# A raw Bass kernel for a ShuffleNet-style unit: grouped 1x1 conv, depthwise 3x3, grouped 1x1 conv, folded batch norms and residual ReLU, pipelined over five engines

A Trainium2 kernel in raw Bass, reviewed for correctness before it was run.

## The reference

~~~python
import numpy as np
import jax
import jax.numpy as jnp
def _softmax(x, axis=-1):
    return jax.nn.softmax(x, axis=axis)
def _gelu(x):
    return jax.nn.gelu(x, approximate=True)
def _silu(x):
    return jax.nn.silu(x)
def _sigmoid(x):
    return jax.nn.sigmoid(x)
def _layernorm(x, axis=-1, eps=1e-5):
    m = jnp.mean(x, axis=axis, keepdims=True)
    v = jnp.var(x, axis=axis, keepdims=True)
    return (x - m) / jnp.sqrt(v + eps)
def _scatter_add(tgt, idx, src, axis=0):
    return tgt.at[idx].add(src)
def _segment_sum(src, seg, n):
    return jax.ops.segment_sum(src, seg, n)
kernel_name = 'mk_conv_seq_d1_conv_nhwc512_499dba'
def setup_inputs(seed: int = 0):
    np.random.seed(seed)
    _w = jnp.asarray
    def _rec_inputs():
        import jax
        import jax.numpy as jnp
        _gk = jax.random.key(seed)
        x = -8.268e-05 + 0.9999 * jax.random.normal(jax.random.fold_in(_gk, 1), (32, 56, 56, 512), jnp.float32)
        return x
    x = _rec_inputs()
    def _L0_conv_setup():
        import jax, jax.numpy as jnp
        import numpy as np
        EPS = 0.001
        G = 8
        def bn(x, gamma, beta, mean, var):
            return gamma * (x - mean) * jax.lax.rsqrt(var + EPS) + beta
        def group_conv1x1(x, w, b):
            n, h, wd, c = x.shape
            g = w.shape[0]
            xg = x.reshape(n, h, wd, g, c // g)
            y = jnp.einsum('nhwgc,gcd->nhwgd', xg, w)
            return y.reshape(n, h, wd, -1) + b
        def channel_shuffle(x, g):
            n, h, w, c = x.shape
            return x.reshape(n, h, w, g, c // g).transpose(0, 1, 2, 4, 3).reshape(n, h, w, c)
        def depthwise3x3(x, w, b):
            c = x.shape[-1]
            y = jax.lax.conv_general_dilated(x, w, window_strides=(1, 1), padding='SAME', dimension_numbers=('NHWC', 'HWIO', 'NHWC'), feature_group_count=c)
            return y + b
        key = jax.random.key(seed)
        ks = jax.random.split(key, 4)
        N, H, W, C = (32, 56, 56, 512)
        B = C // 4
        d = {'x': jax.random.normal(ks[0], (N, H, W, C), jnp.float32), 'w1': jax.random.normal(ks[1], (G, C // G, B // G), jnp.float32) * 0.05, 'b1': jnp.zeros((B,), jnp.float32), 'dw_w': jax.random.normal(ks[2], (3, 3, 1, B), jnp.float32) * 0.05, 'dw_b': jnp.zeros((B,), jnp.float32), 'w2': jax.random.normal(ks[3], (G, B // G, C // G), jnp.float32) * 0.05, 'b2': jnp.zeros((C,), jnp.float32)}
        for i, ch in [(1, B), (2, B), (3, B), (4, C)]:
            d[f'bn{i}_g'] = jnp.ones((ch,), jnp.float32)
            d[f'bn{i}_b'] = jnp.zeros((ch,), jnp.float32)
            d[f'bn{i}_m'] = jnp.zeros((ch,), jnp.float32)
            d[f'bn{i}_v'] = jnp.ones((ch,), jnp.float32)
        return d
    _L0_conv_all = _L0_conv_setup()
    _L0_conv_in = {k: v for k, v in _L0_conv_all.items() if k in ('w1', 'b1', 'bn1_g', 'bn1_b', 'bn1_m', 'bn1_v', 'dw_w', 'dw_b', 'bn2_g', 'bn2_b', 'bn2_m', 'bn2_v', 'bn3_g', 'bn3_b', 'bn3_m', 'bn3_v', 'w2', 'b2', 'bn4_g', 'bn4_b', 'bn4_m', 'bn4_v', )}
    del _L0_conv_all
    return {
        "x": x,
        "L0_conv_w1": _L0_conv_in["w1"],
        "L0_conv_b1": _L0_conv_in["b1"],
        "L0_conv_bn1_g": _L0_conv_in["bn1_g"],
        "L0_conv_bn1_b": _L0_conv_in["bn1_b"],
        "L0_conv_bn1_m": _L0_conv_in["bn1_m"],
        "L0_conv_bn1_v": _L0_conv_in["bn1_v"],
        "L0_conv_dw_w": _L0_conv_in["dw_w"],
        "L0_conv_dw_b": _L0_conv_in["dw_b"],
        "L0_conv_bn2_g": _L0_conv_in["bn2_g"],
        "L0_conv_bn2_b": _L0_conv_in["bn2_b"],
        "L0_conv_bn2_m": _L0_conv_in["bn2_m"],
        "L0_conv_bn2_v": _L0_conv_in["bn2_v"],
        "L0_conv_bn3_g": _L0_conv_in["bn3_g"],
        "L0_conv_bn3_b": _L0_conv_in["bn3_b"],
        "L0_conv_bn3_m": _L0_conv_in["bn3_m"],
        "L0_conv_bn3_v": _L0_conv_in["bn3_v"],
        "L0_conv_w2": _L0_conv_in["w2"],
        "L0_conv_b2": _L0_conv_in["b2"],
        "L0_conv_bn4_g": _L0_conv_in["bn4_g"],
        "L0_conv_bn4_b": _L0_conv_in["bn4_b"],
        "L0_conv_bn4_m": _L0_conv_in["bn4_m"],
        "L0_conv_bn4_v": _L0_conv_in["bn4_v"],
    }
def reference(x, L0_conv_w1, L0_conv_b1, L0_conv_bn1_g, L0_conv_bn1_b, L0_conv_bn1_m, L0_conv_bn1_v, L0_conv_dw_w, L0_conv_dw_b, L0_conv_bn2_g, L0_conv_bn2_b, L0_conv_bn2_m, L0_conv_bn2_v, L0_conv_bn3_g, L0_conv_bn3_b, L0_conv_bn3_m, L0_conv_bn3_v, L0_conv_w2, L0_conv_b2, L0_conv_bn4_g, L0_conv_bn4_b, L0_conv_bn4_m, L0_conv_bn4_v):
    import jax
    import jax.numpy as jnp
    def _L0_conv_ref(x, w1, b1, bn1_g, bn1_b, bn1_m, bn1_v, dw_w, dw_b, bn2_g, bn2_b, bn2_m, bn2_v, bn3_g, bn3_b, bn3_m, bn3_v, w2, b2, bn4_g, bn4_b, bn4_m, bn4_v):
        import jax, jax.numpy as jnp
        import numpy as np
        EPS = 0.001
        G = 8
        def bn(x, gamma, beta, mean, var):
            return gamma * (x - mean) * jax.lax.rsqrt(var + EPS) + beta
        def group_conv1x1(x, w, b):
            n, h, wd, c = x.shape
            g = w.shape[0]
            xg = x.reshape(n, h, wd, g, c // g)
            y = jnp.einsum('nhwgc,gcd->nhwgd', xg, w)
            return y.reshape(n, h, wd, -1) + b
        def channel_shuffle(x, g):
            n, h, w, c = x.shape
            return x.reshape(n, h, w, g, c // g).transpose(0, 1, 2, 4, 3).reshape(n, h, w, c)
        def depthwise3x3(x, w, b):
            c = x.shape[-1]
            y = jax.lax.conv_general_dilated(x, w, window_strides=(1, 1), padding='SAME', dimension_numbers=('NHWC', 'HWIO', 'NHWC'), feature_group_count=c)
            return y + b
        h = group_conv1x1(x, w1, b1)
        h = jax.nn.relu(bn(h, bn1_g, bn1_b, bn1_m, bn1_v))
        h = channel_shuffle(h, G)
        h = bn(depthwise3x3(h, dw_w, dw_b), bn2_g, bn2_b, bn2_m, bn2_v)
        h = bn(h, bn3_g, bn3_b, bn3_m, bn3_v)
        h = bn(group_conv1x1(h, w2, b2), bn4_g, bn4_b, bn4_m, bn4_v)
        return jax.nn.relu(x + h)
    def _gn(v, G=32, eps=1e-5):
        B_, H_, W_, C_ = v.shape
        g = v.reshape(B_, H_, W_, G, C_ // G)
        m = jnp.mean(g, axis=(1, 2, 4), keepdims=True)
        s = jnp.var(g, axis=(1, 2, 4), keepdims=True)
        return ((g - m) / jnp.sqrt(s + eps)).reshape(v.shape)
    def _ln_c(v, eps=1e-6):
        m = jnp.mean(v, axis=-1, keepdims=True)
        s = jnp.var(v, axis=-1, keepdims=True)
        return (v - m) / jnp.sqrt(s + eps)
    def _ln_t(v, eps=1e-5):
        m = jnp.mean(v, axis=-1, keepdims=True)
        s = jnp.var(v, axis=-1, keepdims=True)
        return (v - m) / jnp.sqrt(s + eps)
    def _to_tokens(v):
        B_, H_, W_, C_ = v.shape
        return v.reshape(B_, H_ * W_, C_)
    def _from_tokens(t, like):
        return t.reshape(like.shape)
    x = _L0_conv_ref(x, L0_conv_w1, L0_conv_b1, L0_conv_bn1_g, L0_conv_bn1_b, L0_conv_bn1_m, L0_conv_bn1_v, L0_conv_dw_w, L0_conv_dw_b, L0_conv_bn2_g, L0_conv_bn2_b, L0_conv_bn2_m, L0_conv_bn2_v, L0_conv_bn3_g, L0_conv_bn3_b, L0_conv_bn3_m, L0_conv_bn3_v, L0_conv_w2, L0_conv_b2, L0_conv_bn4_g, L0_conv_bn4_b, L0_conv_bn4_m, L0_conv_bn4_v)
    return x
_drawn_inputs = setup_inputs
def setup_inputs(seed=0):
    import zlib
    import numpy as np
    out = dict(_drawn_inputs(seed))
    spreads = {'L0_conv_b1': (0.0, 0.8),
     'L0_conv_bn1_g': (1.0, 0.6),
     'L0_conv_bn1_b': (0.0, 0.8),
     'L0_conv_bn1_m': (0.0, 0.8),
     'L0_conv_bn1_v': (1.0, 0.6),
     'L0_conv_dw_b': (0.0, 0.373),
     'L0_conv_bn2_g': (1.0, 0.6),
     'L0_conv_bn2_b': (0.0, 0.349),
     'L0_conv_bn2_m': (0.0, 0.349),
     'L0_conv_bn2_v': (1.0, 0.6),
     'L0_conv_bn3_g': (1.0, 0.6),
     'L0_conv_bn3_b': (0.0, 0.461),
     'L0_conv_bn3_m': (0.0, 0.344),
     'L0_conv_bn3_v': (1.0, 0.6),
     'L0_conv_b2': (0.0, 0.1),
     'L0_conv_bn4_g': (1.0, 0.577),
     'L0_conv_bn4_b': (0.0, 0.1),
     'L0_conv_bn4_m': (0.0, 0.1),
     'L0_conv_bn4_v': (1.0, 0.6)}
    factors = {'L0_conv_w1': 6.776, 'L0_conv_dw_w': 5.215}
    for name, (base, spread) in spreads.items():
        noise = np.random.default_rng([zlib.crc32(name.encode()), seed]).standard_normal(out[name].shape)
        drawn = base * np.exp(spread * noise) if base else spread * noise
        out[name] = jnp.asarray(drawn.astype(out[name].dtype))
    for name, factor in factors.items():
        out[name] = (out[name] * factor).astype(out[name].dtype)
    return out
~~~

## The kernel

A first version; none has passed the check yet.

The kernel streams 112 chunks of 896 pixels through a seven-slot ring. PE transposes x and does both grouped convolutions plus two depthwise taps, DVE does the other seven taps and seeds the output banks with x plus bias, and ACT evacuates PSUM with the ReLUs. All batch norms are folded at setup into weights, a scale and bias for the first ReLU, and one output bias row. The channel shuffle is absorbed by permuting the middle parameters and the rows of `w2_sb`. Hand-written semaphores order the engines, and the second convolution runs three chunks behind the first so that the stages overlap.

~~~python
import concourse.bass as bass
from concourse import mybir
from contextlib import ExitStack
FP32 = mybir.dt.float32
ALU = mybir.AluOpType
ACT = mybir.ActivationFunctionType
P = 128
N_IMG, H, W, C = 32, 56, 56, 512
GROUPS = 8
B = C // 4
KC = C // P
CIN, MID = C // GROUPS, B // GROUPS
EPS = 1e-3
TILES = 7
CHUNK = TILES * P
HALF_ROWS = CHUNK // W // 2
HALF = HALF_ROWS * W
HALVES_PER_IMAGE = H // HALF_ROWS
RING = 7
LOOPS = N_IMG * H * W // CHUNK // RING
LAG = 3
AHEAD = 3
T_BANKS, OUT_BANKS = 2, 3
PE_TAPS = [(-1, 0), (1, 0)]
DVE_TAPS = [(dr, dc) for dc in (-1, 1) for dr in (0, -1, 1)] + [(0, 0)]
TAP0 = 0
DW_B, G2, B2, M2, V2, G3, B3, M3, V3, C1_B, G1, B1, M1, V1 = range(9, 23)
N_PAR = 23
O_B, O_G4, O_B4, O_M4, O_V4 = range(5)
def tap_column(dr, dc):
    return TAP0 + 3 * (dr + 1) + dc + 1
def region(q, dr, dc):
    r0 = 1 if q == 0 and dr == -1 else 0
    r1 = HALF_ROWS - 1 if q == HALVES_PER_IMAGE - 1 and dr == 1 else HALF_ROWS
    return r0, r1, max(0, -dc), W - max(0, dc)
def build(nc, x, w1, w2, par_mid, par_out, out):
    x_c = x.rearrange("(t p) c -> p t c", p=P)
    out_c = out.rearrange("(t p) c -> p t c", p=P)
    ctx = ExitStack()
    with ctx:
        def sb(name, shape):
            return ctx.enter_context(nc.sbuf_tensor(name, shape, FP32))
        def pb(name):
            return ctx.enter_context(nc.psum_tensor(name, [P, 512], FP32))
        def sem(name):
            return ctx.enter_context(nc.semaphore(name))
        x_sb = sb("x_sb", [P, RING, TILES, C])
        xT = sb("xT", [P, KC, CHUNK])
        r_sb = sb("r_sb", [P, RING * CHUNK])
        s_sb = sb("s_sb", [P, RING * CHUNK])
        w1_sb = sb("w1_sb", [P, KC, 2 * MID])
        w2_sb = sb("w2_sb", [P, C])
        par = sb("par", [P, N_PAR])
        po = sb("po", [P, 5, C])
        bias_sb = sb("bias_sb", [P, C])
        ident = sb("ident", [P, P])
        diag = sb("diag", [P, len(PE_TAPS), P])
        beta_b = sb("beta_b", [P, P])
        tmp = sb("tmp", [P, 16])
        newton = sb("newton", [P, C])
        sq_in, sq_out = sb("sq_in", [P, 3 + C]), sb("sq_out", [P, 3 + C])
        t_ps = [pb(f"t_ps{i}") for i in range(T_BANKS)]
        o_ps = [pb(f"o_ps{i}") for i in range(OUT_BANKS)]
        c_ps = pb("c_ps")
        d_ps = [pb(f"d_ps{i}") for i in range(2)]
        loaded = [sem(f"loaded{i}") for i in range(RING)]
        stored = [sem(f"stored{i}") for i in range(RING)]
        params_in = sem("params_in")
        zeroed = sem("zeroed")
        ident_done = sem("ident_done")
        sqrt_in, sqrt_done = sem("sqrt_in"), sem("sqrt_done")
        prep = sem("prep")
        weights_ready = sem("weights_ready")
        beta_done = sem("beta_done")
        banks_written = sem("banks_written")
        setup_done = sem("setup_done")
        t_done = sem("t_done")
        xt_ready = sem("xt_ready")
        c1_done = sem("c1_done")
        r_ready = sem("r_ready")
        taps_done = sem("taps_done")
        dchain = sem("dchain")
        s_ready = sem("s_ready")
        seeded = sem("seeded")
        c2_done = sem("c2_done")
        out_ready = sem("out_ready")
        block = ctx.enter_context(nc.Block())
        def wait(eng, s, count):
            if not (isinstance(count, int) and count <= 0):
                eng.wait_ge(s, count)
        def out_bank(i, t):
            return (TILES * (i % RING) + t) % OUT_BANKS
        def before_in_bank(i, t):
            return next(d for d in range(1, 2 * OUT_BANKS)
                        if out_bank(i + (t - d) // TILES, (t - d) % TILES) == out_bank(i, t))
        def steps(eng, step):
            for i in range(RING):
                step(0, i)
            with eng.Fori(1, LOOPS) as loop:
                for i in range(RING):
                    step(loop, i)
            for i in range(LAG):
                step(LOOPS, i)
        def chunk_exists(loop, i, lag):
            return not isinstance(loop, int) or 0 <= RING * loop + i - lag < RING * LOOPS
        @block.sync
        def _(sp):
            sp.dma_start(par[:, :], par_mid).then_inc(params_in, 16)
            for k in range(5):
                sp.dma_start(po[:, k, :], par_out[k:k + 1, :].broadcast_to([P, C])).then_inc(params_in, 16)
            sp.wait_ge(zeroed, 2)
            w1_g = w1.rearrange("(k e) c m -> e c k m", e=2)
            for e in range(2):
                sp.dma_start(w1_sb[e * CIN:(e + 1) * CIN, :, e * MID:(e + 1) * MID], w1_g[e]).then_inc(params_in, 16)
            for j in range(MID):
                sp.dma_start(w2_sb[j:j + MID * (GROUPS - 1) + 1:MID, CIN * (j // 2):CIN * (j // 2 + 1)],
                             w2[j // 2, GROUPS * (j % 2):GROUPS * (j % 2 + 1), :]).then_inc(params_in, 16)
            def load(loop, i):
                g = loop * RING + i
                sp.dma_start(x_sb[:, i % RING], x_c[:, bass.ds(g * TILES, TILES), :]).then_inc(loaded[i % RING], 16)
            for i in range(RING - 1):
                load(0, i)
            def step(loop, i):
                if chunk_exists(loop, i, LAG):
                    g = loop * RING + i - LAG
                    sp.wait_ge(out_ready, (g + 1) * TILES)
                    slot = (i - LAG) % RING
                    sp.dma_start(out_c[:, bass.ds(g * TILES, TILES), :], x_sb[:, slot]).then_inc(stored[slot], 16)
                if chunk_exists(loop, i, -AHEAD) and not (isinstance(loop, int) and RING * loop + i + AHEAD < RING - 1):
                    ahead = i + AHEAD
                    slot = ahead % RING
                    g = loop * RING + ahead
                    wait(sp, stored[slot], 16 * (loop + ahead // RING))
                    sp.dma_start(x_sb[:, slot], x_c[:, bass.ds(g * TILES, TILES), :]).then_inc(loaded[slot], 16)
            for i in range(RING):
                step(0, i)
            with sp.Fori(1, LOOPS - 1) as loop:
                for i in range(RING):
                    step(loop, i)
            for i in range(RING + LAG):
                step(LOOPS - 1 + i // RING, i % RING)
            for slot in range(RING):
                sp.wait_ge(stored[slot], 16 * LOOPS)
        @block.gpsimd
        def _(pool):
            pool.memset(w1_sb[:, :, :], 0.0).then_inc(zeroed, 1)
            pool.memset(w2_sb[:, :], 0.0).then_inc(zeroed, 1)
            pool.memset(ident[:, :], 0.0).then_inc(ident_done, 1)
            pool.wait_ge(ident_done, 1)
            pool.affine_select(out=ident[:, :], in_=ident[:, :], compare_op=ALU.not_equal, fill=1.0, base=0,
                               pattern=[[-1, P]], channel_multiplier=1).then_inc(ident_done, 1)
        @block.scalar
        def _(act):
            act.wait_ge(sqrt_in, 1)
            nc.scalar.activation(sq_out[:, :], sq_in[:, :], ACT.Sqrt).then_inc(sqrt_done, 1)
            act.wait_ge(setup_done, 1)
            def copy_xt(loop, i, t):
                act.wait_ge(t_done, (loop * RING + i) * TILES + t + 1)
                nc.scalar.copy(xT[:, :, t * P:(t + 1) * P],
                               t_ps[t % T_BANKS][:, :].rearrange("p (k m) -> p k m", k=KC)).then_inc(xt_ready, 1)
            def relu_r(loop, i, e):
                n = (loop * RING + i) * 2 + e
                act.wait_ge(c1_done, n + 1)
                at = ((2 * i + e) % (2 * RING)) * HALF
                nc.scalar.activation(r_sb[:, at:at + HALF], c_ps[:, 0:HALF], ACT.Relu, bias=tmp[:, 15:16],
                                     scale=tmp[:, 14:15]).then_inc(r_ready, 1)
            def relu_out(loop, i, t):
                act.wait_ge(c2_done, (loop * RING + i) * TILES + t + 1)
                nc.scalar.activation(x_sb[:, i % RING, t], o_ps[out_bank(i, t)][:, :], ACT.Relu).then_inc(out_ready, 1)
            def step(loop, i):
                for t in range(TILES):
                    if chunk_exists(loop, i, 0):
                        copy_xt(loop, i, t)
                    if chunk_exists(loop, i, LAG):
                        relu_out(loop, i - LAG, t)
                    if t == 0 and chunk_exists(loop, i, 1):
                        relu_r(loop, i - 1, 1)
                    if t == 4 and chunk_exists(loop, i, 0):
                        relu_r(loop, i, 0)
            steps(act, step)
        @block.vector
        def _(dve):
            count = [0]
            def then(ins):
                count[0] += 1
                ins.then_inc(prep, 1)
                dve.wait_ge(prep, count[0])
            def col(c):
                return par[:, c:c + 1]
            def tcol(c):
                return tmp[:, c:c + 1]
            dve.wait_ge(params_in, 16 * (1 + 5 + 2 + MID))
            for k, v in enumerate((V1, V2, V3)):
                then(nc.vector.tensor_scalar(sq_in[:, k:k + 1], col(v), EPS, None, ALU.add))
            nc.vector.tensor_scalar(sq_in[:, 3:3 + C], po[:, O_V4, :], EPS, None, ALU.add).then_inc(sqrt_in, 1)
            dve.wait_ge(sqrt_done, 1)
            then(nc.vector.reciprocal(sq_out[:, :], sq_out[:, :]))
            full = [(sq_in[:, 0:3], sq_out[:, 0:3], newton[:, 0:3]), (sq_in[:, 3:3 + C], sq_out[:, 3:3 + C], newton[:, :])]
            for _ in range(2):
                for v, y, n in full:
                    then(nc.vector.tensor_tensor(n, y, y, ALU.mult))
                    then(nc.vector.tensor_tensor(n, n, v, ALU.mult))
                    then(nc.vector.tensor_scalar(n, n, -0.5, 1.5, ALU.mult, ALU.add))
                    then(nc.vector.tensor_tensor(y, y, n, ALU.mult))
            inv1, inv2, inv3, inv4 = sq_out[:, 0:1], sq_out[:, 1:2], sq_out[:, 2:3], sq_out[:, 3:3 + C]
            then(nc.vector.tensor_tensor(tcol(14), col(G1), inv1, ALU.mult))
            then(nc.vector.tensor_tensor(tcol(0), col(C1_B), col(M1), ALU.subtract))
            then(nc.vector.scalar_tensor_tensor(tcol(15), tcol(0), tcol(14), col(B1), ALU.mult, ALU.add))
            then(nc.vector.tensor_tensor(tcol(1), col(G2), inv2, ALU.mult))
            then(nc.vector.tensor_tensor(tcol(2), col(G3), inv3, ALU.mult))
            then(nc.vector.tensor_tensor(tcol(3), tcol(1), tcol(2), ALU.mult))
            then(nc.vector.tensor_tensor(tcol(4), col(DW_B), col(M2), ALU.subtract))
            then(nc.vector.scalar_tensor_tensor(tcol(5), tcol(4), tcol(1), col(B2), ALU.mult, ALU.add))
            then(nc.vector.tensor_tensor(tcol(6), tcol(5), col(M3), ALU.subtract))
            then(nc.vector.scalar_tensor_tensor(tcol(7), tcol(6), tcol(2), col(B3), ALU.mult, ALU.add))
            then(nc.vector.tensor_scalar(par[:, TAP0:TAP0 + 9], par[:, TAP0:TAP0 + 9], tcol(3), None, ALU.mult))
            then(nc.vector.tensor_tensor(newton[:, :], po[:, O_G4, :], inv4, ALU.mult))
            then(nc.vector.tensor_tensor(w2_sb[:, :], w2_sb[:, :], newton[:, :], ALU.mult))
            then(nc.vector.tensor_tensor(bias_sb[:, :], po[:, O_B, :], po[:, O_M4, :], ALU.subtract))
            then(nc.vector.tensor_tensor(bias_sb[:, :], bias_sb[:, :], newton[:, :], ALU.mult))
            then(nc.vector.tensor_tensor(bias_sb[:, :], bias_sb[:, :], po[:, O_B4, :], ALU.add))
            dve.wait_ge(ident_done, 2)
            for k, (dr, dc) in enumerate(PE_TAPS):
                then(nc.vector.tensor_scalar(diag[:, k], ident[:, :], col(tap_column(dr, dc)), None, ALU.mult))
            then(nc.vector.memset(beta_b[:, :], 1.0))
            nc.vector.tensor_scalar(beta_b[:, :], beta_b[:, :], tcol(7), None, ALU.mult).then_inc(weights_ready, 1)
            dve.wait_ge(banks_written, OUT_BANKS)
            nc.vector.tensor_tensor(bias_sb[:, :], bias_sb[:, :], o_ps[0][:, :], ALU.add).then_inc(setup_done, 1)
            dve.wait_ge(setup_done, 1)
            def seed(loop, i, t):
                before = (loop * RING + i) * TILES + t - before_in_bank(i, t)
                wait(dve, out_ready, before + 1)
                nc.vector.tensor_tensor(o_ps[out_bank(i, t)][:, :], x_sb[:, i % RING, t], bias_sb[:, :],
                                        ALU.add).then_inc(seeded, 1)
            def tap(loop, h, k):
                q = h % HALVES_PER_IMAGE
                n = loop * 2 * RING + h
                base = (h % (2 * RING)) * HALF
                dr, dc = DVE_TAPS[k]
                r0, r1, c0, c1 = region(q, dr, dc)
                if k == 0:
                    dve.wait_ge(taps_done, n + 1)
                else:
                    dve.wait_ge(dchain, (len(DVE_TAPS) - 1) * n + k)
                acc = d_ps[h % 2][:, 0:HALF].rearrange("p (r c) -> p r c", c=W)[:, r0:r1, c0:c1]
                at = base + (r0 + dr) * W
                src = r_sb[:, at:at + (r1 - r0) * W].rearrange("p (r c) -> p r c", c=W)[:, :, c0 + dc:c1 + dc]
                weight = par[:, tap_column(dr, dc):tap_column(dr, dc) + 1]
                if k < len(DVE_TAPS) - 1:
                    nc.vector.scalar_tensor_tensor(acc, src, weight, acc, ALU.mult, ALU.add).then_inc(dchain, 1)
                else:
                    s3 = s_sb[:, base:base + HALF].rearrange("p (r c) -> p r c", c=W)
                    nc.vector.scalar_tensor_tensor(s3, src, weight, acc, ALU.mult, ALU.add).then_inc(s_ready, 1)
            def step(loop, i):
                work = [(h, k) for h, lag in ((2 * i - 3, 2), (2 * i - 2, 1)) if chunk_exists(loop, i, lag)
                        for k in range(len(DVE_TAPS))]
                for t in range(TILES):
                    if chunk_exists(loop, i, LAG):
                        seed(loop, i - LAG, t)
                    for h, k in work[2 * t:2 * t + 2]:
                        tap(loop, h, k)
                assert len(work) <= 2 * TILES
            steps(dve, step)
        @block.tensor
        def _(pe):
            pe.wait_ge(weights_ready, 1)
            for k in range(OUT_BANKS):
                nc.tensor.matmul(o_ps[k][:, :], beta_b[:, :], w2_sb[:, :], start=True, stop=True).then_inc(banks_written, 1)
            pe.wait_ge(setup_done, 1)
            def transpose_tile(loop, i, t):
                if t == 0:
                    pe.wait_ge(loaded[i % RING], 16 * (loop + 1))
                n = (loop * RING + i) * TILES + t
                wait(pe, xt_ready, n - (T_BANKS - 1) if t else n)
                for k in range(KC):
                    last = nc.tensor.transpose(t_ps[t % T_BANKS][:, k * P:(k + 1) * P],
                                               x_sb[:, i % RING, t, k * P:(k + 1) * P], ident[:, :])
                last.then_inc(t_done, 1)
            def conv1(loop, i, e):
                n = (loop * RING + i) * 2 + e
                pe.wait_ge(xt_ready, (loop * RING + i) * TILES + (TILES if e else TILES // 2 + 1))
                wait(pe, r_ready, n)
                for k in range(KC):
                    last = nc.tensor.matmul(c_ps[2 * MID * k:2 * MID * (k + 1), 0:HALF], w1_sb[:, k],
                                            xT[:, k, e * HALF:(e + 1) * HALF], start=True, stop=True)
                last.then_inc(c1_done, 1)
            def pe_taps(loop, h):
                q = h % HALVES_PER_IMAGE
                n = loop * 2 * RING + h
                base = (h % (2 * RING)) * HALF
                wait(pe, s_ready, n - 1)
                pe.wait_ge(r_ready, n + (1 if q == HALVES_PER_IMAGE - 1 else 2))
                order = PE_TAPS if q else PE_TAPS[::-1]
                for m, (dr, dc) in enumerate(order):
                    r0, r1, _, _ = region(q, dr, dc)
                    last = nc.tensor.matmul(d_ps[h % 2][:, r0 * W:r1 * W], diag[:, PE_TAPS.index((dr, dc))],
                                            r_sb[:, base + (r0 + dr) * W:base + (r1 + dr) * W],
                                            start=m == 0, stop=m == len(order) - 1)
                last.then_inc(taps_done, 1)
            def conv2(loop, i, t):
                n = loop * RING + i
                pe.wait_ge(s_ready, n * 2 + (1 if (t + 1) * P <= HALF else 2))
                pe.wait_ge(seeded, n * TILES + t + 1)
                at = (i % RING) * CHUNK + t * P
                nc.tensor.matmul(o_ps[out_bank(i, t)][:, :], s_sb[:, at:at + P], w2_sb[:, :], start=False, stop=True,
                                 skip_group_check=True).then_inc(c2_done, 1)
            def step(loop, i):
                for t in range(TILES):
                    if chunk_exists(loop, i, 0):
                        transpose_tile(loop, i, t)
                    if chunk_exists(loop, i, LAG):
                        conv2(loop, i - LAG, t)
                    if t == 0 and chunk_exists(loop, i, 1):
                        conv1(loop, i - 1, 1)
                    if t == 1 and chunk_exists(loop, i, 2):
                        pe_taps(loop, 2 * i - 3)
                    if t == 3 and chunk_exists(loop, i, 1):
                        pe_taps(loop, 2 * i - 2)
                    if t == 4 and chunk_exists(loop, i, 0):
                        conv1(loop, i, 0)
            steps(pe, step)
INPUTS = ["x", "L0_conv_w1", "L0_conv_w2", "par_mid", "par_out"]
def kernel(x, L0_conv_w1, L0_conv_b1, L0_conv_bn1_g, L0_conv_bn1_b, L0_conv_bn1_m, L0_conv_bn1_v, L0_conv_dw_w,
           L0_conv_dw_b, L0_conv_bn2_g, L0_conv_bn2_b, L0_conv_bn2_m, L0_conv_bn2_v, L0_conv_bn3_g, L0_conv_bn3_b,
           L0_conv_bn3_m, L0_conv_bn3_v, L0_conv_w2, L0_conv_b2, L0_conv_bn4_g, L0_conv_bn4_b, L0_conv_bn4_m,
           L0_conv_bn4_v):
    import numpy as np
    from concourse import bacc
    from concourse.bass_utils import run_bass_kernel_spmd
    shuffled = [np.asarray(a).reshape(-1, B) for a in (
        L0_conv_dw_w, L0_conv_dw_b, L0_conv_bn2_g, L0_conv_bn2_b, L0_conv_bn2_m, L0_conv_bn2_v,
        L0_conv_bn3_g, L0_conv_bn3_b, L0_conv_bn3_m, L0_conv_bn3_v)]
    plain = [np.asarray(a).reshape(1, B) for a in (
        L0_conv_b1, L0_conv_bn1_g, L0_conv_bn1_b, L0_conv_bn1_m, L0_conv_bn1_v)]
    after = np.concatenate(shuffled)
    after = after.reshape(-1, MID, GROUPS).transpose(0, 2, 1).reshape(-1, B)
    par_mid = np.ascontiguousarray(np.concatenate([after] + plain).T)
    par_out = np.stack([np.asarray(a) for a in (
        L0_conv_b2, L0_conv_bn4_g, L0_conv_bn4_b, L0_conv_bn4_m, L0_conv_bn4_v)])
    arrays = {
        "x": np.ascontiguousarray(np.asarray(x).reshape(N_IMG * H * W, C)),
        "L0_conv_w1": np.ascontiguousarray(L0_conv_w1),
        "L0_conv_w2": np.ascontiguousarray(L0_conv_w2),
        "par_mid": par_mid,
        "par_out": par_out,
    }
    nc = bacc.Bacc("TRN2", target_bir_lowering=False, num_devices=1)
    args = [nc.dram_tensor(name, arrays[name].shape, FP32, kind="ExternalInput").ap() for name in INPUTS]
    out = nc.dram_tensor("out", (N_IMG * H * W, C), FP32, kind="ExternalOutput").ap()
    build(nc, *args, out)
    result = run_bass_kernel_spmd(nc, [arrays], core_ids=[0])
    return result.results[0]["out"].reshape(N_IMG, H, W, C)
~~~

## The check

The check is the build for the chip, then a run in the instruction-level simulator with its race detector on. The run must end, and the outputs must be finite and agree with the reference within bounds. The ways it can end:

A. it passes
B. a data race: two accesses to the same memory (SBUF, PSUM or DRAM) that nothing orders, a PSUM bank conflict among them
C. a semaphore race: a wait that different increments can meet, or an increment or clear that is not ordered with a wait and can change what the wait sees
D. deadlock or hang: instructions wait on each other for ever, whether the build finds the cycle, the simulator stops, or the run times out
E. NaN or inf turns up in an output or on the way
F. wrong values: finite, but they differ from the reference by more than the check allows
G. a read of memory that was never written or still holds another tile's data, or an access out of bounds
H. the build refuses the kernel: no space, an operand or instruction that the hardware rules do not allow, or a check of the builder such as low-precision accumulation
I. the chip stops the program with an error

## The review, before the run

**Engine order (least trusted).** Every stream is in order, so the interleaving in the `step` functions must agree across engines. Take step i=3 with loop=0, the first with `chunk_exists(loop, i, LAG)` true.

- DVE at t=0 issues `seed(0, 0)`, which needs no wait, and `seeded` becomes 1. It then issues `work[0:2]`, which is taps 0 and 1 of half `2 * i - 3` = 3. Tap 0 executes `dve.wait_ge(taps_done, n + 1)`, so it waits for 4. The seed for t=1 comes after these taps.
- PE has run `pe_taps` for half 0 in step 1 and halves 1 and 2 in step 2, so `taps_done` is 3.
- PE in step 3, t=0, does the transpose, `conv2(0, 0)` and `conv1(2, 1)`. At t=1 it does the transpose and then `conv2(0, 1)`. That executes `pe.wait_ge(seeded, n * TILES + t + 1)`, so it waits for 2. Only after it comes `if t == 1 ...: pe_taps(loop, 2 * i - 3)`, which would raise `taps_done` to 4.

PE therefore waits for the second seed. That seed sits behind a DVE tap, and the tap waits for a PE matmul queued behind the same `conv2`. No other engine increments either semaphore. ACT then stops in `relu_out(0, 1)` on `c2_done` 2, and SP stops on `out_ready` 7. This is a closed cycle in the first pass, independent of timing.

The second half is safe. Its tap 0 is DVE work item 7, after `seed` t=3, and PE issues `pe_taps(2i-2)` at t=3 after `conv2` t=3. Issuing `pe_taps(2i-3)` at t=0 would break the cycle, since its waits on `r_ready` 2i-1 and `s_ready` 2i-4 are met by the previous step.

**Could anything fail earlier?**
- Space: about 188,000 bytes of SBUF per partition and exactly 8 PSUM banks (2+3+1+2). Both fit.
- Setup: 24 DMAs match `16 * (1 + 5 + 2 + MID)`, and the memsets precede the weight DMAs through `zeroed`. DVE chains its setup through `prep`, and `weights_ready`, `banks_written` and `setup_done` order DVE, PE and ACT.
- `t_ps`: t=0 waits for `n` because tiles 6 and 0 share bank 0. Other tiles wait for `n - 1`. Correct.
- `xT`, single buffer: `conv1(i-1, 1)` precedes `transpose(i, 1)` on PE, so `copy_xt` of tiles 3 to 6 comes after that read.
- `c_ps` is held by `r_ready` n and `d_ps` by `s_ready` n-1. `dchain` counts 6 per half, and the waits of 6n+k match.
- `o_ps`: 49 tiles modulo 3 shifts the bank at the ring seam. `before_in_bank` gives distance 1 for (0,0), 4 for (0,1) and (0,2), then 3. Correct.
- Written bits: the setup matmuls cover each output bank with `start=True`, and none clears it later. As the Trainium skill's PSUM page states, a matmul without the first flag then adds onto the DVE seed.
- `x_sb`: DVE has no wait on `loaded`, but `taps_done` from the previous step carries PE's wait.
- SP loads and stores: `16 * (loop + ahead // RING)` equals the earlier stores of that slot, and the tail stores chunks 109 to 111.

**Values.** The shuffle permutation, the `w2_sb` rows g*16+m, the `w1_sb` blocks, the row and column edges in `region`, and the bias folding agree with the reference. Two Newton steps refine the reciprocal square root. No uninitialised read was found.

Chances: A 2%, B 2%, C 1%, D 91%, E 0.5%, F 1%, G 0.5%, H 1.5%, I 0.5%.

Forecast: D

## The result

The version deadlocked.

~~~text
DeadlockException: Deadlock detected!
simulate(): machine quiescent with 33 timeline(s) still parked — deadlock:
  core 0 I-1103: parked on SemWait { wait: SyncWait { sync_type: semaphore, id: 128, ant_name: Some("taps_done"), wait_mode: sem_ge_imm, wait_value: Some(4), wait_reg: None }, receive_overhead_ns: 7 }
  core 0 I-1105: parked on DeviceAcquire { device: Engine { engine: DVE, component: WAIT_STAGE }, role: OTHER, parts: DeviceParts { mask: 65535, mode: 0 } }
  core 0 I-1106: parked on DeviceAcquire { device: Engine { engine: DVE, component: WAIT_STAGE }, role: OTHER, parts: DeviceParts { mask: 65535, mode: 0 } }
  core 0 I-1108: parked on DeviceAcquire { device: Engine { engine: DVE, component: WAIT_STAGE }, role: OTHER, parts: DeviceParts { mask: 65535, mode: 0 } }
  core 0 I-1110: parked on DeviceAcquire { device: Engine { engine: DVE, component: WAIT_STAGE }, role: OTHER, parts: DeviceParts { mask: 65535, mode: 0 } }
  core 0 I-1111: parked on DeviceAcquire { device: Engine { engine: DVE, component: WAIT_STAGE }, role: OTHER, parts: DeviceParts { mask: 65535, mode: 0 } }
  core 0 I-1113: parked on DeviceAcquire { device: Engine { engine: DVE, component: WAIT_STAGE }, role: OTHER, parts: DeviceParts { mask: 65535, mode: 0 } }
  core 0 I-1115: parked on DeviceAcquire { device: Engine { engine: DVE, component: WAIT_STAGE }, role: OTHER, parts: DeviceParts { mask: 65535, mode: 0 } }
  core 0 I-1117: parked on DeviceAcquire { device: Engine { engine: DVE, component: WAIT_STAGE }, role: OTHER, parts: DeviceParts { mask: 65535, mode: 0 } }
  core 0 I-1125: parked on DeviceAcquire { device: Engine { engine: DVE, component: ISSUE_QUEUE }, role: OTHER, parts: DeviceParts { mask: 65535, mode: 0 } }
  core 0 I-2165: parked on DeviceAcquire { device: Engine { engine: PE, component: WAIT_STAGE }, role: OTHER, parts: DeviceParts { mask: 65535, mode: 0 } }
  core 0 I-2165: parked on SemWait { wait: SyncWait { sync_type: semaphore, id: 131, ant_name: Some("seeded"), wait_mode: sem_ge_imm, wait_value: Some(2), wait_reg: None }, receive_overhead_ns: 29 }
  core 0 I-2167: parked on DeviceAcquire { device: Engine { engine: PE, component: WAIT_STAGE }, role: OTHER, parts: DeviceParts { mask: 65535, mode: 0 } }
  core 0 I-3356: parked on SemWait { wait: SyncWait { sync_type: semaphore, id: 96, ant_name: Some("barrier_Pool_Activation_PE_DVE_SP_gather"), wait_mode: sem_ge_imm, wait_value: Some(4), wait_reg: None }, receive_overhead_ns: 8 }
  core 0 I-353: parked on SemWait { wait: SyncWait { sync_t
~~~

## The repair

A later version passed the same check. Against the failing version:

~~~diff
--- before.py
+++ after.py
@@ -312,12 +312,12 @@
                         conv2(loop, i - LAG, t)
                     if t == 0 and chunk_exists(loop, i, 1):
                         conv1(loop, i - 1, 1)
-                    if t == 1 and chunk_exists(loop, i, 2):
-                        pe_taps(loop, 2 * i - 3)
-                    if t == 3 and chunk_exists(loop, i, 1):
+                    if t == 1 and chunk_exists(loop, i, 1):
                         pe_taps(loop, 2 * i - 2)
                     if t == 4 and chunk_exists(loop, i, 0):
                         conv1(loop, i, 0)
+                    if t == 6 and chunk_exists(loop, i, 1):
+                        pe_taps(loop, 2 * i - 1)
             steps(pe, step)
 INPUTS = ["x", "L0_conv_w1", "L0_conv_w2", "par_mid", "par_out"]
 def kernel(x, L0_conv_w1, L0_conv_b1, L0_conv_bn1_g, L0_conv_bn1_b, L0_conv_bn1_m, L0_conv_bn1_v, L0_conv_dw_w,
~~~

## Which parts matter

Each of these was run through the same check:

- only the part of the repair at lines 315 to 317 (from `if t == 1 and chunk_exists(loop, i, 2):`) of the failing version: read memory that it had not written, or went out of bounds ("RuntimeError: Attempt to read data for psum tensor d_ps1 (id: 8) accessed memory that's uninitialized")
- only the part of the repair at lines 321 to 321 (from `steps(pe, step)`) of the failing version: failed with a data race ("PsumBankConflict: PSUM bank conflict (core 0): DVE READ(d_ps1) and the earlier PE WRITE(d_ps1) both use PSUM bank 7, partitions 0-31, and nothing orders them: the earlier instruction is PE instruction #88 and engine DVE is only synchronized with PE instructions through #75. Two engines may not access one 2048-byte PSUM bank within the same 32-partition quadrant at the same time, reads included and whether or not their bytes overlap (here partitions 0-127 on PE and 0-127 on DVE): the bank is one single-ported RAM per partition and the hardware does not ar")

## Why

DVE and PE each run their instructions in program order, and the two `step` functions put the same work in incompatible orders. The cycle closes in step 3 of the first pass (loop 0, i=3), the first step for which `chunk_exists(loop, i, LAG)` holds.

**Code order on DVE, step 3.**
- At t=0 it issues `seed(loop, i - LAG, t)` for chunk 0, tile 0. That seed needs no wait, and it raises `seeded` to 1.
- Then come `work[0:2]`, the first two taps of half 2i-3 = 3. Tap 0 runs `dve.wait_ge(taps_done, n + 1)`, which is a wait for 4.
- The seed of tile 1, which would raise `seeded` to 2, stands after these taps, at t=1.

**Code order on PE.**
- Step 1 runs `pe_taps` for half 0, and step 2 for halves 1 and 2. `taps_done` is therefore 3 when step 3 starts.
- In step 3, t=0 holds the transpose, `conv2(0, 0)` and `conv1(2, 1)`.
- At t=1 the transpose is followed by `conv2(0, 1)`, which runs `pe.wait_ge(seeded, n * TILES + t + 1)`, a wait for 2.
- Only after that stands `pe_taps(loop, 2 * i - 3)`, which would raise `taps_done` to 4.

So DVE waits for half 3's matmuls, which PE has queued behind `conv2(0, 1)`. PE waits for the seed of tile 1, which DVE has queued behind the tap. Only DVE increments `seeded` and only PE increments `taps_done`. The tool shows this pair: I-1103 parked on `taps_done` with `wait_value: Some(4)`, and I-2165 on `seeded` with `wait_value: Some(2)`. Steps 1 and 2 escape because `conv2` does not run there yet.

**The repair.** The odd half of chunk i-1 moves from t=1 of the next step to t=6 of this one, as `pe_taps(loop, 2 * i - 1)` with lag 1. Halves 0 and 1 now run in step 1, and 2 and 3 in step 2. `taps_done` can thus reach 4 before PE's first wait on `seeded`, and DVE's first tap of half 3 depends on nothing behind `conv2(0, 1)`.

The new place meets its own waits:
- Half 3 needs `r_ready` 5. The fifth half comes from `conv1(2, 0)` at t=4 of step 2, ahead of t=6.
- It needs `s_ready` 2, and DVE issues the last tap of half 1 at t=3 of step 2.

This cures the cycle by reordering; no wait is weakened.

**The parts.** Neither works alone.
- Lines 315 to 317 alone remove the old call for odd halves and add none. PE then never writes `d_ps1`. Later even halves still raise the `taps_done` counter, so DVE passes its wait and reads `d_ps1` uninitialised, as reported.
- The insertion before line 321 alone runs odd halves twice. Counting PE matmuls and transposes from one, #75 is the last matmul of half 1 at t=6 of step 1, and #88 is the first matmul of its second run at t=1 of step 2. That run waits on `s_ready` 0, which is no wait, so it collides with DVE's read of `d_ps1`.

**Not settled.** The repair also moves `pe_taps(loop, 2 * i - 2)` from t=3 to t=1. In the failing order that call was not in the cycle: DVE reaches it as work item 7, after the seed of t=3. Leaving it at t=3 should work too (not run). The review's other cure, half 2i-3 at t=0, is also not run.

## On a chip

The kernel would hang on a chip as well: the semaphore waits are in the program itself, and nothing else increments `seeded` or `taps_done`. The Trainium skill's PSUM page describes VectorE's queue as strict FIFO and matmuls as starting and completing in program order, so the hardware would not reorder its way out, and the run would be expected to end in the execute timeout. No run on a chip is shown.

## The review in hindsight

The review forecast D and named the cycle with the semaphore values that the tool later printed. The deciding step was to write out one step on both engines and compare positions: "The seed for t=1 comes after these taps" on DVE, against "Only after it comes `if t == 1 ...: pe_taps(loop, 2 * i - 3)`" on PE. It picked the right step by asking when `chunk_exists(loop, i, LAG)` first holds, and it counted `taps_done` as 3 at that point.

It also separated the half that deadlocks from the half that does not, by finding that work item 7 falls after the seed of t=3. The repair is consistent with that, though moving only the odd half was not run.

Its proposed cure, moving `pe_taps(2i-3)` to t=0, differs from the repair and is not run. The printed log is cut off, so its statements about where ACT and SP stop are derived from the code and not confirmed by the output. No real flaw in the reasoning shows.

## What to carry to other kernels

In a hand-synchronised pipeline, write out one step for each pair of engines that wait on each other, in issue order. For every wait, check that the increment it needs does not stand behind a wait on something this engine issues later. Begin with the first step in which all the lagged stages are active, because earlier steps may skip the wait that closes the cycle.

When moving a producer within such a step, move it whole: a counting semaphore does not say which item was produced. Here dropping the old call let DVE read a bank never written, and keeping both calls gave a PSUM bank conflict.
